# Prologue of the gated cross-attention/MoE kernel: K-projection copies divided between the Vector and Scalar engines, and the Vector engine's batch-0 sequence rewritten

A Trainium2 kernel in raw Bass, reviewed for correctness before it was run.

## The reference

~~~python
import numpy as np
import jax
import jax.numpy as jnp
def _softmax(x, axis=-1):
    return jax.nn.softmax(x, axis=axis)
def _gelu(x):
    return jax.nn.gelu(x, approximate=True)
def _silu(x):
    return jax.nn.silu(x)
def _sigmoid(x):
    return jax.nn.sigmoid(x)
def _layernorm(x, axis=-1, eps=1e-05):
    m = jnp.mean(x, axis=axis, keepdims=True)
    v = jnp.var(x, axis=axis, keepdims=True)
    return (x - m) / jnp.sqrt(v + eps)
def _scatter_add(tgt, idx, src, axis=0):
    return tgt.at[idx].add(src)
def _segment_sum(src, seg, n):
    return jax.ops.segment_sum(src, seg, n)
kernel_name = 'mk_flamingo_gated_d1_seqx_r8_5c7a4e'
def setup_inputs(seed: int=0):
    np.random.seed(seed)
    _w = jnp.asarray
    def _rec_inputs():
        import jax
        import jax.numpy as jnp
        _rk = jax.random.key(seed)
        x = 0.5 + 0.2887 * jax.random.normal(jax.random.fold_in(_rk, 1), (4, 256, 256), jnp.float32)
        _lenS = 256 - jax.random.randint(jax.random.fold_in(_rk, 7), (4,), 0, max(1, 256 // 4) + 1, jnp.int32)
        _lenS2 = 256 - jax.random.randint(jax.random.fold_in(_rk, 8), (4,), 0, max(1, 256 // 4) + 1, jnp.int32)
        _ctx_512P = jax.random.normal(jax.random.fold_in(_rk, 11), (4, 16, 64), jnp.float32)
        _ctx_512c = jax.random.dirichlet(jax.random.fold_in(_rk, 511), 0.3 * jnp.ones((16,), jnp.float32), (4, 256))
        _ctx_512t = jnp.einsum('bsk,bkd->bsd', _ctx_512c, _ctx_512P)
        _ctx_512t = _ctx_512t * jax.lax.rsqrt(jnp.mean(jnp.square(_ctx_512t)) + 1e-12) * 0.953939
        ctx_512 = -0.000392918 + 0.999932 * (_ctx_512t + 0.3 * jax.random.normal(jax.random.fold_in(_rk, 611), (4, 256, 64), jnp.float32))
        _g = jax.random.normal(jax.random.fold_in(_rk, 9001), (2, 1), jnp.float32)
        _g = jnp.sign(_g) * jnp.maximum(jnp.abs(_g), 1.0) + (_g == 0) * 1.0
        g_xattn = _g[0]
        g_ffn = _g[1]
        return (x, ctx_512, g_xattn, g_ffn)
    x, ctx_512, g_xattn, g_ffn = _rec_inputs()
    def _L0_xattn_setup():
        import jax, jax.numpy as jnp
        import numpy as np
        B, N, D = (16, 256, 64)
        H = 4
        TOP_K_RATIO = 0.3
        key = jax.random.key(seed)
        k1, k2, k3, k4 = jax.random.split(key, 4)
        h = jax.random.normal(k1, (B, N, D), dtype=jnp.float32)
        adj_raw = jax.random.uniform(k2, (B, N, N), dtype=jnp.float32)
        lim = 1.0 / np.sqrt(D)
        Wq = jax.random.uniform(k3, (D, D), minval=-lim, maxval=lim, dtype=jnp.float32)
        Wk = jax.random.uniform(k4, (D, D), minval=-lim, maxval=lim, dtype=jnp.float32)
        gamma_raw = jnp.float32(-0.85)
        return {'h': h, 'adj_raw': adj_raw, 'Wq': Wq, 'Wk': Wk, 'gamma_raw': gamma_raw}
    _L0_xattn_all = _L0_xattn_setup()
    _L0_xattn_in = {k: v for k, v in _L0_xattn_all.items() if k in ('Wq', 'Wk', 'gamma_raw')}
    del _L0_xattn_all
    def _L0_ffn_setup():
        import jax, jax.numpy as jnp
        import numpy as np
        B, S, H = (2, 128, 256)
        E, K = (8, 2)
        I = 176
        IS = 704
        WSCALE = 0.02
        key = jax.random.key(seed)
        ks = jax.random.split(key, 9)
        f32 = jnp.float32
        return {'hidden_states': jax.random.normal(ks[0], (B, S, H), dtype=f32), 'gate_w': jax.random.normal(ks[1], (E, H), dtype=f32) * WSCALE, 'w_gate': jax.random.normal(ks[2], (E, H, I), dtype=f32) * WSCALE, 'w_up': jax.random.normal(ks[3], (E, H, I), dtype=f32) * WSCALE, 'w_down': jax.random.normal(ks[4], (E, I, H), dtype=f32) * WSCALE, 'sw_gate': jax.random.normal(ks[5], (H, IS), dtype=f32) * WSCALE, 'sw_up': jax.random.normal(ks[6], (H, IS), dtype=f32) * WSCALE, 'sw_down': jax.random.normal(ks[7], (IS, H), dtype=f32) * WSCALE, 'shared_gate_w': jax.random.normal(ks[8], (H, 1), dtype=f32) * WSCALE}
    _L0_ffn_all = _L0_ffn_setup()
    _L0_ffn_in = {k: v for k, v in _L0_ffn_all.items() if k in ('gate_w', 'w_gate', 'w_up', 'w_down', 'sw_gate', 'sw_up', 'sw_down', 'shared_gate_w')}
    del _L0_ffn_all
    return {'x': x, 'ctx_512': ctx_512, 'g_xattn': g_xattn, 'g_ffn': g_ffn, 'L0_xattn_Wq': _L0_xattn_in['Wq'], 'L0_xattn_Wk': _L0_xattn_in['Wk'], 'L0_xattn_gamma_raw': _L0_xattn_in['gamma_raw'], 'L0_ffn_gate_w': _L0_ffn_in['gate_w'], 'L0_ffn_w_gate': _L0_ffn_in['w_gate'], 'L0_ffn_w_up': _L0_ffn_in['w_up'], 'L0_ffn_w_down': _L0_ffn_in['w_down'], 'L0_ffn_sw_gate': _L0_ffn_in['sw_gate'], 'L0_ffn_sw_up': _L0_ffn_in['sw_up'], 'L0_ffn_sw_down': _L0_ffn_in['sw_down'], 'L0_ffn_shared_gate_w': _L0_ffn_in['shared_gate_w']}
def reference(x, ctx_512, g_xattn, g_ffn, L0_xattn_Wq, L0_xattn_Wk, L0_xattn_gamma_raw, L0_ffn_gate_w, L0_ffn_w_gate, L0_ffn_w_up, L0_ffn_w_down, L0_ffn_sw_gate, L0_ffn_sw_up, L0_ffn_sw_down, L0_ffn_shared_gate_w):
    import jax
    import jax.numpy as jnp
    def _L0_xattn_ref(h, adj_raw, Wq, Wk, gamma_raw):
        import jax, jax.numpy as jnp
        import numpy as np
        B, N, D = (16, 256, 64)
        H = 4
        TOP_K_RATIO = 0.3
        b, n, dm = h.shape
        d = dm // H
        Q = (h @ Wq.T).reshape(b, n, H, d).transpose(0, 2, 1, 3)
        K = (h @ Wk.T).reshape(b, n, H, d).transpose(0, 2, 1, 3)
        sim = jnp.einsum('bhnd,bhmd->bnm', Q, K) / (jnp.sqrt(jnp.float32(d)) * H)
        k = max(1, int(n * TOP_K_RATIO))
        topk_vals = jax.lax.top_k(sim, k)[0]
        threshold = topk_vals[:, :, -1:]
        sparse_mask = (sim >= threshold).astype(sim.dtype)
        A_learned = jax.nn.sigmoid(sim) * sparse_mask
        A_learned = (A_learned + jnp.swapaxes(A_learned, -1, -2)) * 0.5
        gamma = jax.nn.sigmoid(gamma_raw)
        return (1.0 - gamma) * adj_raw + gamma * A_learned
    def _L0_ffn_ref(hidden_states, gate_w, w_gate, w_up, w_down, sw_gate, sw_up, sw_down, shared_gate_w):
        import jax, jax.numpy as jnp
        import numpy as np
        B, S, H = (2, 128, 256)
        E, K = (8, 2)
        I = 176
        IS = 704
        WSCALE = 0.02
        x = hidden_states
        logits = jnp.einsum('bsh,eh->bse', x, gate_w)
        probs = jax.nn.softmax(logits, axis=-1)
        top_w, top_i = jax.lax.top_k(probs, K)
        top_w = top_w / jnp.sum(top_w, axis=-1, keepdims=True)
        onehot = jax.nn.one_hot(top_i, E, dtype=x.dtype)
        combine = jnp.einsum('bsk,bske->bse', top_w, onehot)
        g = jnp.einsum('bsh,ehi->besi', x, w_gate)
        u = jnp.einsum('bsh,ehi->besi', x, w_up)
        h = jax.nn.silu(g) * u
        expert_out = jnp.einsum('besi,eih->besh', h, w_down)
        moe_out = jnp.einsum('besh,bse->bsh', expert_out, combine)
        sh = jax.nn.silu(x @ sw_gate) * (x @ sw_up)
        shared_out = sh @ sw_down
        shared_gate = jax.nn.sigmoid(x @ shared_gate_w)
        return moe_out + shared_out * shared_gate
    x = x + jnp.tanh(g_xattn[0]) * _L0_xattn_ref(ctx_512, _layernorm(x, axis=-1), L0_xattn_Wq, L0_xattn_Wk, L0_xattn_gamma_raw)
    x = x + jnp.tanh(g_ffn[0]) * _L0_ffn_ref(_layernorm(x, axis=-1), L0_ffn_gate_w, L0_ffn_w_gate, L0_ffn_w_up, L0_ffn_w_down, L0_ffn_sw_gate, L0_ffn_sw_up, L0_ffn_sw_down, L0_ffn_shared_gate_w)
    return x
_drawn_inputs = setup_inputs
def setup_inputs(seed=0):
    import zlib
    import numpy as np
    out = dict(_drawn_inputs(seed))
    spreads = {}
    factors = {'L0_ffn_gate_w': 6.78,
     'L0_ffn_w_gate': 5.976,
     'L0_ffn_w_up': 5.918,
     'L0_ffn_w_down': 5.914,
     'L0_ffn_sw_gate': 4.158,
     'L0_ffn_sw_up': 4.136,
     'L0_ffn_sw_down': 4.135,
     'L0_ffn_shared_gate_w': 8.0}
    for name, (base, spread) in spreads.items():
        noise = np.random.default_rng([zlib.crc32(name.encode()), seed]).standard_normal(out[name].shape)
        drawn = base * np.exp(spread * noise) if base else spread * noise
        out[name] = jnp.asarray(drawn.astype(out[name].dtype))
    for name, factor in factors.items():
        out[name] = (out[name] * factor).astype(out[name].dtype)
    return out
~~~

## The kernel before

This version failed with a data race:

~~~text
RaceCondition: Single-core race (core 0)
WRITE(adj) without proper synchronization with prior op READ(adj) which is DVE instruction #49, but this WRITE is only synchronized with DVE instructions through #48.
Prior Instruction I-2172 : DVE TensorScalarPtr wait:S[base_done]>=2 out=[dt.float32@xs_set:[[2048, 128], [1, 512]]] in=[dt.float32@adj_set:[[512, 128], [1, 512]], dt.float32@coef_set+2:[[4, 128], [1, 1]], dt.float32@xs_set:[[2048, 128], [1, 512]]] op0=AluOpType.mult reverse0=False op1=AluOpType.add reverse1=False apply_transpose=False is_tensor_scalar_addr=False is_scalar_tensor_tensor=True is_tensor_tensor_scan=False negate_second_output=False  update:S[x2a_done]++1
Current Instruction I-2181 : DVE TensorScalarPtr wait:S[topk_step]>=37 out=[dt.float32@adj_set:[[512, 128], [1, 256]]] in=[dt.float32@sim_set:[[512, 128], [1, 256]], dt.float32@top8_set+3:[[16, 128], [1, 1]], dt.float32@th1_set:[[512, 128], [1, 256]]] op0=AluOpType.is_ge reverse0=False op1=AluOpType.mult reverse1=False apply_transpose=False is_tensor_scalar_addr=False is_scalar_tensor_tensor=True is_tensor_tensor_scan=False negate_second_output=False  update:S[adj_done]++1
~~~

~~~python
from contextlib import ExitStack
import concourse.bass as bass
from concourse import mybir
ALU = mybir.AluOpType
ACT = mybir.ActivationFunctionType
F32 = mybir.dt.float32
F32R = mybir.dt.float32r
U32 = mybir.dt.uint32
P = 128
NB, NTOK, D, DC = 4, 256, 256, 64
KD = D // P
E, EI, SI = 8, 176, 704
MOE_CH = E * EI // P
CHUNKS = (E * EI + SI) // P
TAIL = E * EI + SI - CHUNKS * P
PAIRS = CHUNKS // 2
SLOTS = PAIRS + 1
TOPK = int(NTOK * 0.3)
ROUNDS = (TOPK + 7) // 8
EPS = 1e-5
CW = 10
CB_WRITES = (MOE_CH + 1) // 2
BIG = 3.0e38
assert 2 * PAIRS == CHUNKS and TAIL == 64 and NTOK == 2 * P
PIECE = 1024
PIECES = []
for _q in range(CHUNKS // 4):
    PIECES += [("gu", 4 * _q), ("gu", 4 * _q + 2), ("wd", 4 * _q)]
PIECES += [("tail", CHUNKS)]
C_IOTA, C_HALF, C_SCAL, C_GW = P, P + 8, P + 9, P + 12
CONST = C_GW + KD * CW
WCOLS = PIECE * (len(PIECES) - 1) + 512
RING = 5
WARM = 8
EARLY = 7
def gu_at(chunk):
    n = PIECES.index(("tail", CHUNKS) if chunk == CHUNKS else ("gu", chunk - chunk % 2))
    return n, n * PIECE + (0 if chunk == CHUNKS else 512 * (chunk % 2))
def wd_at(chunk):
    n = PIECES.index(("tail", CHUNKS) if chunk == CHUNKS else ("wd", chunk - chunk % 4))
    return n, n * PIECE + (256 if chunk == CHUNKS else 256 * (chunk % 4))
def build(nc, x, qk_in, sel, const, wpack, out):
    x_v = x.rearrange("b (r p) d -> p (b r) d", p=P)
    out_v = out.rearrange("b (r p) d -> p (b r) d", p=P)
    NSLOT = NB * SLOTS
    with ExitStack() as ctx:
        def sb(name, shape, dt=F32):
            return ctx.enter_context(nc.sbuf_tensor(name, shape, dt))
        def sem(name):
            return ctx.enter_context(nc.semaphore(name))
        def bank(name):
            return ctx.enter_context(nc.psum_tensor(name, [P, 512], F32))
        gate_ps = [bank("gate0"), bank("gate1")]
        up_ps = [bank("up0"), bank("up1")]
        cb_ps = bank("cb")
        down_ps = [bank("down0"), bank("down1")]
        misc_ps = bank("misc")
        xs = sb("xs", [P, 2 * NB, D])
        qk_sb = sb("qk_sb", [DC, 2 * DC + NB * NTOK])
        w_qk = qk_sb[:, 0:2 * DC]
        ctxT = qk_sb[:, 2 * DC:]
        qT = sb("qT", [DC, NB * NTOK])
        kT = sb("kT", [DC, NB * NTOK])
        const_sb = sb("const_sb", [P, CONST])
        ident = const_sb[:, 0:P]
        iota8 = const_sb[:, C_IOTA:C_IOTA + 8]
        minus_half = const_sb[:, C_HALF:C_HALF + 1]
        scal_sb = const_sb[:, C_SCAL:C_SCAL + 3]
        gw_raw = const_sb[:, C_GW:C_GW + KD * CW]
        idle = sb("idle", [P, 512], mybir.dt.bfloat16)
        tscal = sb("tscal", [P, 3])
        coef = sb("coef", [P, 4])
        c_res, c_adj, c_ffn = coef[:, 1:2], coef[:, 2:3], tscal[:, 1:2]
        gw_hi = sb("gw_hi", [P, KD * CW], F32R)
        gw_lo = sb("gw_lo", [P, KD * CW], F32R)
        sel_raw = sb("sel_raw", [2 * CW, MOE_CH * P])
        sel_r = sb("sel_r", [2 * CW, MOE_CH * P], F32R)
        shared_w = sb("shared_w", [P, NB, 2])
        raw = sb("raw", [P, RING, PIECE])
        w_hi = sb("w_hi", [P, WCOLS], F32R)
        w_lo = sb("w_lo", [P, WCOLS], F32R)
        sim = sb("sim", [P, 2, NTOK])
        work = sb("work", [P, 2, NTOK])
        top8 = sb("top8", [P, 2, 8])
        th1 = sb("th1", [P, 2, NTOK])
        adj = sb("adj", [P, 2, NTOK])
        st1 = sb("st1", [P, 2, 6])
        mv1 = sb("mv1", [P, NB, 2, 2])
        ln1 = sb("ln1", [P, NB, 4, 2])
        st2 = sb("st2", [P, 2, 6])
        mv2 = sb("mv2", [P, 2, 2])
        rs2 = sb("rs2", [P, 2, 2])
        y = sb("y", [P, 2, D])
        yT_hi = sb("yT_hi", [P, NB, 2 * NTOK], F32R)
        yT_lo = sb("yT_lo", [P, NB, 2 * NTOK], F32R)
        lg = sb("lg", [P, 2, CW])
        lmax = sb("lmax", [P, 2, 8])
        lidx = sb("lidx", [P, 2, 8], U32)
        lidf = sb("lidf", [P, 2, 8])
        dz = sb("dz", [P, 2, 2])
        tdz = sb("tdz", [P, 2, 2])
        wts = sb("wts", [P, 2, 3])
        pick = sb("pick", [P, 2, 8])
        comb = sb("comb", [P, 2, CW])
        comb_split = sb("comb_split", [P, 2, 2 * CW])
        cT = sb("cT", [2 * CW, NB * NTOK], F32R)
        act_in = sb("act_in", [P, 1])
        act_out = sb("act_out", [P, 1])
        silu_sb = sb("silu_sb", [P, 2, 512])
        h32 = sb("h32", [P, 2, 512])
        h_hi = sb("h_hi", [P, 3, 512], F32R)
        h_lo = sb("h_lo", [P, 3, 512], F32R)
        comb_hi = sb("comb_hi", [P, 2, CW], F32R)
        qk0_in, ctx_in, sel_in, const_in = (sem(n) for n in ("qk0_in", "ctx_in", "sel_in", "const_in"))
        x_in = [sem(f"x_in{b}") for b in range(NB)]
        raw_in = [sem(f"raw_in{s}") for s in range(RING)]
        out_sent = sem("out_sent")
        qk_ready, sim_ready, adjT_ready, yT_ready, logit_ready, cT_ready = (sem(n) for n in (
            "qk_ready", "sim_ready", "adjT_ready", "yT_ready", "logit_ready", "cT_ready"))
        gu_ready, cb_ready, down_done = sem("gu_ready"), sem("cb_ready"), sem("down_done")
        tscal_done, q_copied, sim_copied, tanh_done, th1_done, base_done, sel_done = (sem(n) for n in (
            "tscal_done", "q_copied", "sim_copied", "tanh_done", "th1_done", "base_done", "sel_done"))
        yhi_done, tdz_done, cT_copied, silu_done, hhi_done, whi_done = (sem(n) for n in (
            "yhi_done", "tdz_done", "cT_copied", "silu_done", "hhi_done", "whi_done"))
        zeroed, xstat_step, mv1_done, topk_step, adj_done, x2a_done, x2_done = (sem(n) for n in (
            "zeroed", "xstat_step", "mv1_done", "topk_step", "adj_done", "x2a_done", "x2_done"))
        stat2_step, mv2_done, y_done, ylo_done, route_step, dz_done, comb_done = (sem(n) for n in (
            "stat2_step", "mv2_done", "y_done", "ylo_done", "route_step", "dz_done", "comb_done"))
        t2_done, hid_done, moe_added, out_done, k_copied, shared_done = (sem(n) for n in (
            "t2_done", "hid_done", "moe_added", "out_done", "k_copied", "shared_done"))
        gw_split, coef_step, ln1_step, ln1_done = (sem(n) for n in (
            "gw_split", "coef_step", "ln1_step", "ln1_done"))
        rs2_step, rs2_done, wlo_done, hlo_done = (sem(n) for n in (
            "rs2_step", "rs2_done", "wlo_done", "hlo_done"))
        def sim_bank(b, r):
            return down_ps[1][:, 0:NTOK] if b == 0 and r == 1 else misc_ps[:, r * NTOK:(r + 1) * NTOK]
        def qk_bank(b):
            return (up_ps[1], gate_ps[0], gate_ps[1], up_ps[0])[b]
        def hidden_made(eng, s):
            if s % SLOTS < CB_WRITES:
                eng.wait_ge(hid_done, s // SLOTS * CB_WRITES + s % SLOTS + 1)
            else:
                eng.wait_ge(t2_done, s + 1)
        block = ctx.enter_context(nc.Block())
        @block.sync
        def _(sp):
            first = 2 * DC + NTOK
            sp.dma_start(qk_sb[:, 0:first], qk_in[:, 0:first]).then_inc(qk0_in, 16)
            for n in range(len(PIECES)):
                if n >= RING:
                    sp.wait_ge(wlo_done, n - RING + 1)
                w = min(PIECE, WCOLS - n * PIECE)
                sp.dma_start(raw[:, n % RING, 0:w], wpack[:, n * PIECE:n * PIECE + w]).then_inc(raw_in[n % RING], 16)
                if n == 0:
                    sp.dma_start(qk_sb[:, first:], qk_in[:, first:]).then_inc(ctx_in, 16)
                if n < NB:
                    b = n
                    sp.dma_start(xs[:, 2 * b:2 * b + 2, :], x_v[:, 2 * b:2 * b + 2, :]).then_inc(x_in[b], 16)
            for i in range(2 * NB):
                sp.wait_ge(out_done, i + 1)
                sp.dma_start(out_v[:, i, :], xs[:, i, :]).then_inc(out_sent, 16)
            sp.wait_ge(out_sent, 16 * 2 * NB)
        @block.tensor
        def _(pe):
            def query_key(b, ps):
                pe.matmul(ps[:, 0:NTOK], w_qk, ctxT[:, b * NTOK:(b + 1) * NTOK],
                          start=True, stop=True).then_inc(qk_ready, 1)
            def similarity(b):
                pe.wait_ge(q_copied, b + 1)
                pe.wait_ge(k_copied, b + 1)
                for r in range(2):
                    i = 2 * b + r
                    pe.matmul(sim_bank(b, r), qT[:, i * P:(i + 1) * P], kT[:, b * NTOK:(b + 1) * NTOK],
                              start=True, stop=True).then_inc(sim_ready, 1)
            def transpose_adj(b):
                pe.wait_ge(adj_done, 2 * (b + 1))
                for r in range(2):
                    for c in range(2):
                        last = pe.transpose(misc_ps[:, r * NTOK + c * P:r * NTOK + (c + 1) * P],
                                            adj[:, c, r * P:(r + 1) * P], ident)
                last.then_inc(adjT_ready, 1)
            def transpose_y(b):
                pe.wait_ge(y_done, 2 * (b + 1))
                for k in range(KD):
                    for r in range(2):
                        last = pe.transpose(misc_ps[:, k * NTOK + r * P:k * NTOK + (r + 1) * P],
                                            y[:, r, k * P:(k + 1) * P], ident)
                last.then_inc(yT_ready, 1)
            def logits(b):
                pe.wait_ge(yhi_done, b + 1)
                pe.wait_ge(ylo_done, b + 1)
                pe.wait_ge(gw_split, 2)
                for r in range(2):
                    for k in range(KD):
                        at = slice(k * NTOK + r * P, k * NTOK + (r + 1) * P)
                        gk = slice(k * CW, (k + 1) * CW)
                        for n, (a, w) in enumerate(((yT_hi, gw_hi), (yT_hi, gw_lo), (yT_lo, gw_hi))):
                            last = pe.matmul(misc_ps[:, r * CW:(r + 1) * CW], a[:, b, at], w[:, gk],
                                             start=(k == 0 and n == 0), stop=(k == KD - 1 and n == 2))
                last.then_inc(logit_ready, 1)
            def transpose_comb(b):
                pe.wait_ge(comb_done, b + 1)
                for r in range(2):
                    last = pe.transpose(misc_ps[0:2 * CW, r * P:(r + 1) * P], comb_split[:, r, :], ident)
                last.then_inc(cT_ready, 1)
            def gate_up(s):
                g, m = s // SLOTS, s % SLOTS
                if m == 0:
                    pe.wait_ge(yhi_done, g + 1)
                    pe.wait_ge(ylo_done, g + 1)
                if s >= 2:
                    pe.wait_ge(silu_done, s - 1)
                    pe.wait_ge(t2_done, s - 1)
                chunks = (2 * m, 2 * m + 1) if m < PAIRS else (CHUNKS,)
                for q, c in enumerate(chunks):
                    n, col = gu_at(c)
                    if g == 0:
                        pe.wait_ge(whi_done, n + 1)
                        pe.wait_ge(wlo_done, n + 1)
                    for half, dst in enumerate((gate_ps, up_ps) if m < PAIRS else (gate_ps,)):
                        for k in range(KD):
                            wk = slice(col + (half * KD + k) * P, col + (half * KD + k + 1) * P)
                            yk = slice(k * NTOK, (k + 1) * NTOK)
                            for t, (w, a) in enumerate(((w_hi, yT_hi), (w_hi, yT_lo), (w_lo, yT_hi))):
                                last = pe.matmul(dst[s % 2][:, q * NTOK:(q + 1) * NTOK], w[:, wk], a[:, g, yk],
                                                 start=(k == 0 and t == 0), stop=(k == KD - 1 and t == 2))
                last.then_inc(gu_ready, 1)
            def spread_c(s):
                g, m = s // SLOTS, s % SLOTS
                if m >= CB_WRITES:
                    return
                if m == 0:
                    pe.wait_ge(cT_copied, g + 1)
                    pe.wait_ge(sel_done, 1)
                if s >= 1:
                    pe.wait_ge(hid_done, g * CB_WRITES + m)
                for j in range(2 * m, min(2 * m + 2, MOE_CH)):
                    q = j % 2
                    last = pe.matmul(cb_ps[:, q * NTOK:(q + 1) * NTOK], sel_r[:, j * P:(j + 1) * P],
                                     cT[:, g * NTOK:(g + 1) * NTOK], start=True, stop=True)
                last.then_inc(cb_ready, 1)
            def down(s):
                g, m = s // SLOTS, s % SLOTS
                pe.wait_ge(hhi_done, s + 1)
                pe.wait_ge(hlo_done, s + 1)
                if m == 0 and g >= 1:
                    pe.wait_ge(moe_added, g)
                if m == MOE_CH // 2 and g >= 1:
                    pe.wait_ge(out_done, 2 * g)
                chunks = (2 * m, 2 * m + 1) if m < PAIRS else (CHUNKS,)
                for q, c in enumerate(chunks):
                    n, col = wd_at(c)
                    if g == 0:
                        pe.wait_ge(whi_done, n + 1)
                        pe.wait_ge(wlo_done, n + 1)
                    rows = slice(0, P) if c < CHUNKS else slice(P - TAIL, P)
                    wc = slice(col, col + D)
                    for r in range(2):
                        at = slice(q * NTOK + r * P, q * NTOK + (r + 1) * P)
                        for t, (h, w) in enumerate(((h_hi, w_hi), (h_hi, w_lo), (h_lo, w_hi))):
                            last = pe.matmul(down_ps[c >= MOE_CH][:, r * D:(r + 1) * D], h[rows, s % 3, at], w[rows, wc],
                                             start=(c in (0, MOE_CH) and r == 0 and t == 0),
                                             stop=(c in (MOE_CH - 1, CHUNKS) and t == 2),
                                             skip_group_check=True)
                last.then_inc(down_done, 1)
            pe.wait_ge(zeroed, 1)
            for _ in range(WARM):
                pe.matmul(gate_ps[0][:, :], idle[:, 0:P], idle[:, :], start=True, stop=True)
            pe.wait_ge(qk0_in, 16)
            query_key(0, qk_bank(0))
            similarity(0)
            pe.wait_ge(const_in, 16)
            transpose_adj(0)
            pe.wait_ge(ctx_in, 16)
            for b in range(1, NB):
                query_key(b, qk_bank(b))
            pe.wait_ge(x2_done, 1)
            similarity(1)
            pe.wait_ge(sim_copied, 4)
            transpose_y(0)
            logits(0)
            pe.wait_ge(q_copied, NB)
            pe.wait_ge(k_copied, NB)
            for s in range(NSLOT):
                g, m = s // SLOTS, s % SLOTS
                gate_up(s)
                if m == 0:
                    transpose_comb(g)
                if m == 5 and g + 1 < NB:
                    pe.wait_ge(cT_copied, g + 1)
                    transpose_adj(g + 1)
                if m == 6 and g + 2 < NB:
                    pe.wait_ge(x2_done, g + 2)
                    similarity(g + 2)
                if m == 7 and g + 1 < NB:
                    if g + 2 < NB:
                        pe.wait_ge(sim_copied, 2 * (g + 3))
                    transpose_y(g + 1)
                if m == 8 and g + 1 < NB:
                    logits(g + 1)
                if s >= 2:
                    down(s - 2)
                spread_c(s)
            down(NSLOT - 2)
            down(NSLOT - 1)
        @block.scalar
        def _(act):
            def weights_hi(n):
                w = min(PIECE, WCOLS - n * PIECE)
                act.wait_ge(raw_in[n % RING], 16 * (n // RING + 1))
                act.activation(w_hi[:, n * PIECE:n * PIECE + w], raw[:, n % RING, 0:w], ACT.Copy).then_inc(whi_done, 1)
            def copy_q(b):
                act.wait_ge(qk_ready, b + 1)
                act.activation(qT[:, b * NTOK:(b + 1) * NTOK], qk_bank(b)[0:DC, 0:NTOK], ACT.Copy).then_inc(q_copied, 1)
            def copy_sim(b):
                if b >= 1:
                    act.wait_ge(adj_done, 2 * b)
                for r in range(2):
                    act.wait_ge(sim_ready, 2 * b + r + 1)
                    act.activation(sim[:, r, :], sim_bank(b, r), ACT.Copy).then_inc(sim_copied, 1)
                act.wait_ge(sim_copied, 2 * b + 2)
                act.activation(th1[:, :, :], sim[:, :, :], ACT.Tanh, scale=1.0 / 32).then_inc(tanh_done, 1)
                act.wait_ge(tanh_done, b + 1)
                act.activation(th1[:, :, :], th1[:, :, :], ACT.Copy, bias=1.0).then_inc(th1_done, 1)
            def residual_base(b):
                act.wait_ge(ln1_done, b + 1)
                for r in range(2):
                    act.activation(xs[:, 2 * b + r, :], xs[:, 2 * b + r, :], ACT.Identity,
                                   bias=ln1[:, b, 3, r:r + 1], scale=ln1[:, b, 2, r:r + 1]).then_inc(base_done, 1)
            def split_y(b):
                act.wait_ge(yT_ready, b + 1)
                act.activation(yT_hi[:, b, :], misc_ps[:, :], ACT.Copy).then_inc(yhi_done, 1)
            def silu(s):
                act.wait_ge(gu_ready, s + 1)
                if s >= 2:
                    act.wait_ge(t2_done, s - 1)
                if s % SLOTS < PAIRS:
                    act.activation(silu_sb[:, s % 2, :], gate_ps[s % 2][:, :], ACT.Silu).then_inc(silu_done, 1)
                else:
                    act.activation(silu_sb[P - TAIL:P, s % 2, 0:NTOK], gate_ps[s % 2][0:TAIL, 0:NTOK],
                                   ACT.Silu).then_inc(silu_done, 1)
            def hidden_hi(s):
                hidden_made(act, s)
                if s >= 3:
                    act.wait_ge(down_done, s - 2)
                rows, cols = (slice(0, P), 512) if s % SLOTS < PAIRS else (slice(P - TAIL, P), NTOK)
                act.activation(h_hi[rows, s % 3, 0:cols], h32[rows, s % 2, 0:cols], ACT.Copy).then_inc(hhi_done, 1)
            act.wait_ge(zeroed, 2)
            act.activation(act_out[:, :], act_in[:, :], ACT.Silu)
            copy_q(0)
            copy_sim(0)
            act.wait_ge(const_in, 16)
            act.activation(tscal[:, 0:2], scal_sb[:, 0:2], ACT.Tanh).then_inc(tscal_done, 1)
            act.activation(tscal[:, 2:3], scal_sb[:, 2:3], ACT.Tanh, scale=0.5).then_inc(tscal_done, 1)
            for n in range(EARLY):
                weights_hi(n)
                if n == 2:
                    residual_base(0)
                if n == 4:
                    act.wait_ge(sel_in, 16)
                    act.activation(sel_r[:, :], sel_raw[:, :], ACT.Copy).then_inc(sel_done, 1)
            for b in range(1, NB):
                copy_q(b)
            copy_sim(1)
            split_y(0)
            residual_base(1)
            for s in range(NSLOT):
                g, m = s // SLOTS, s % SLOTS
                if m == 0:
                    act.wait_ge(dz_done, g + 1)
                    act.activation(tdz[:, :, :], dz[:, :, :], ACT.Tanh, scale=0.5).then_inc(tdz_done, 1)
                silu(s)
                if m == 0:
                    act.wait_ge(cT_ready, g + 1)
                    act.activation(cT[:, g * NTOK:(g + 1) * NTOK], misc_ps[0:2 * CW, 0:NTOK], ACT.Copy).then_inc(cT_copied, 1)
                if g == 0 and EARLY + m < len(PIECES):
                    weights_hi(EARLY + m)
                if m == 3 and g >= 1 and g + 1 < NB:
                    residual_base(g + 1)
                if m == 6 and g + 2 < NB:
                    copy_sim(g + 2)
                if m == 7 and g + 1 < NB:
                    split_y(g + 1)
                hidden_hi(s)
        @block.vector
        def _(dve):
            def stats(tile, st, mv, step, done, count):
                for r in range(2):
                    dve.bn_stats(st[:, r, :], tile[:, r, :]).then_inc(step, 1)
                for r in range(2):
                    dve.wait_ge(step, 2 * count + r + 1)
                    dve.bn_aggr(mv[:, r, :], st[:, r, :]).then_inc(done, 1)
            def x_stats(b):
                dve.wait_ge(x_in[b], 16)
                if b >= 1:
                    dve.wait_ge(mv1_done, 2 * b)
                stats(xs[:, 2 * b:2 * b + 2, :], st1, mv1[:, b, :, :], xstat_step, mv1_done, b)
            def topk_rounds(b, first, end):
                def follow(n):
                    if n >= 2:
                        dve.wait_ge(topk_step, n - 1)
                for k in range(first, end):
                    n = b * (4 * ROUNDS - 2) + 4 * k
                    for r in range(2):
                        if k == 0:
                            dve.wait_ge(sim_copied, 2 * b + r + 1)
                        follow(n + r)
                        dve.max(top8[:, r, :], (sim if k == 0 else work)[:, r, :]).then_inc(topk_step, 1)
                    if k < ROUNDS - 1:
                        for r in range(2):
                            follow(n + 2 + r)
                            dve.match_replace(work[:, r, :], top8[:, r, :], (sim if k == 0 else work)[:, r, :],
                                              -BIG).then_inc(topk_step, 1)
            def adjacency(b):
                kth = TOPK - 8 * (ROUNDS - 1) - 1
                dve.wait_ge(th1_done, b + 1)
                if b >= 1:
                    dve.wait_ge(adjT_ready, b)
                for r in range(2):
                    dve.wait_ge(topk_step, (b + 1) * (4 * ROUNDS - 2) - 1 + r)
                    dve.scalar_tensor_tensor(adj[:, r, :], sim[:, r, :], top8[:, r, kth:kth + 1], th1[:, r, :],
                                             ALU.is_ge, ALU.mult).then_inc(adj_done, 1)
                dve.wait_ge(adj_done, 2 * (b + 1))
                dve.wait_ge(base_done, 2 * (b + 1))
                xb = xs[:, 2 * b:2 * b + 2, :]
                dve.scalar_tensor_tensor(xb, adj[:, :, :], c_adj, xb, ALU.mult, ALU.add).then_inc(x2a_done, 1)
            def finish_x2(b):
                xb = xs[:, 2 * b:2 * b + 2, :]
                dve.wait_ge(x2a_done, b + 1)
                dve.wait_ge(adjT_ready, b + 1)
                dve.scalar_tensor_tensor(xb, misc_ps[:, :].rearrange("p (r n) -> p r n", r=2), c_adj, xb,
                                         ALU.mult, ALU.add).then_inc(x2_done, 1)
                dve.wait_ge(x2_done, b + 1)
                stats(xb, st2, mv2, stat2_step, mv2_done, b)
            def normalise(b):
                dve.wait_ge(rs2_done, b + 1)
                if b >= 1:
                    dve.wait_ge(yT_ready, b)
                for r in range(2):
                    dve.tensor_scalar(y[:, r, :], xs[:, 2 * b + r, :], mv2[:, r, 0:1], rs2[:, 1, r:r + 1],
                                      ALU.subtract, ALU.mult).then_inc(y_done, 1)
            def y_lo(b):
                dve.wait_ge(yhi_done, b + 1)
                dve.tensor_tensor(yT_lo[:, b, :], misc_ps[:, :], yT_hi[:, b, :].bitcast(F32),
                                  ALU.subtract).then_inc(ylo_done, 1)
            ROUTE = 15
            def route_first(b):
                n = b * ROUTE
                dve.wait_ge(logit_ready, b + 1)
                dve.tensor_copy(lg[:, :, :], misc_ps[:, 0:2 * CW].rearrange("p (r e) -> p r e", r=2)).then_inc(route_step, 1)
                dve.wait_ge(route_step, n + 1)
                for r in range(2):
                    dve.max(lmax[:, r, :], lg[:, r, 0:E]).then_inc(route_step, 1)
                dve.wait_ge(route_step, n + 3)
                dve.tensor_tensor(dz[:, :, 0:1], lmax[:, :, 0:1], lmax[:, :, 1:2], ALU.subtract).then_inc(route_step, 1)
                dve.wait_ge(route_step, n + 4)
                dve.tensor_copy(dz[:, :, 1:2], lg[:, :, E:E + 1]).then_inc(dz_done, 1)
                for r in range(2):
                    dve.max_index(lidx[:, r, :], lmax[:, r, :], lg[:, r, 0:E]).then_inc(route_step, 1)
                dve.wait_ge(route_step, n + 6)
                dve.tensor_copy(lidf[:, :, :], lidx[:, :, :]).then_inc(route_step, 1)
            def route_second(b):
                n = b * ROUTE + 7
                dve.wait_ge(tdz_done, b + 1)
                dve.tensor_scalar(wts[:, :, 0:2], tdz[:, :, :], 0.5, 0.5, ALU.mult, ALU.add).then_inc(route_step, 1)
                dve.tensor_scalar(wts[:, :, 2:3], tdz[:, :, 0:1], -0.5, 0.5, ALU.mult, ALU.add).then_inc(route_step, 1)
                dve.wait_ge(route_step, n + 2)
                for r in range(2):
                    dve.tensor_scalar(pick[:, r, :], iota8, lidf[:, r, 0:1], wts[:, r, 0:1],
                                      ALU.is_equal, ALU.mult).then_inc(route_step, 1)
                    dve.tensor_scalar(comb[:, r, 0:E], iota8, lidf[:, r, 1:2], wts[:, r, 2:3],
                                      ALU.is_equal, ALU.mult).then_inc(route_step, 1)
                dve.tensor_scalar(shared_w[:, b, :], wts[:, :, 1], c_ffn, None, ALU.mult).then_inc(shared_done, 1)
                dve.wait_ge(route_step, n + 6)
                dve.tensor_tensor(comb[:, :, 0:E], comb[:, :, 0:E], pick[:, :, :], ALU.add).then_inc(route_step, 1)
                dve.wait_ge(route_step, n + 7)
                dve.tensor_copy(comb_hi[:, :, :], comb[:, :, :]).then_inc(route_step, 1)
                dve.wait_ge(route_step, n + 8)
                if b >= 1:
                    dve.wait_ge(cT_ready, b)
                dve.tensor_copy(comb_split[:, :, 0:CW], comb_hi[:, :, :].bitcast(F32))
                dve.tensor_tensor(comb_split[:, :, CW:2 * CW], comb[:, :, :], comb_hi[:, :, :].bitcast(F32),
                                  ALU.subtract).then_inc(comb_done, 1)
            def hidden(s):
                g, m = s // SLOTS, s % SLOTS
                rows, cols, up = (slice(0, P), 512, up_ps) if m < PAIRS else (slice(P - TAIL, P), NTOK, gate_ps)
                dve.wait_ge(silu_done, s + 1)
                if s >= 2:
                    dve.wait_ge(hlo_done, s - 1)
                h = h32[rows, s % 2, 0:cols]
                dve.tensor_tensor(h, silu_sb[rows, s % 2, 0:cols], up[s % 2][rows, 0:cols], ALU.mult).then_inc(t2_done, 1)
                if m >= CB_WRITES:
                    return
                dve.wait_ge(t2_done, s + 1)
                dve.wait_ge(cb_ready, g * CB_WRITES + m + 1)
                moe = h32[:, s % 2, 0:NTOK * min(2, MOE_CH - 2 * m)]
                dve.tensor_tensor(moe, moe, cb_ps[:, 0:moe.shape[1]], ALU.mult).then_inc(hid_done, 1)
            def add_moe(b):
                xb = xs[:, 2 * b:2 * b + 2, :]
                dve.wait_ge(down_done, SLOTS * b + MOE_CH // 2 + 1)
                dve.scalar_tensor_tensor(xb, down_ps[0][:, :].rearrange("p (r n) -> p r n", r=2), c_ffn, xb,
                                         ALU.mult, ALU.add).then_inc(moe_added, 1)
            def add_shared(b):
                dve.wait_ge(moe_added, b + 1)
                dve.wait_ge(shared_done, b + 1)
                dve.wait_ge(down_done, SLOTS * (b + 1))
                for r in range(2):
                    xr = xs[:, 2 * b + r, :]
                    dve.scalar_tensor_tensor(xr, down_ps[1][:, r * D:(r + 1) * D], shared_w[:, b, r:r + 1], xr,
                                             ALU.mult, ALU.add).then_inc(out_done, 1)
            dve.memset(idle[:, :], 0.0).then_inc(zeroed, 1)
            dve.memset(act_in[:, :], 0.0).then_inc(zeroed, 1)
            dve.memset(comb[:, :, :], 0.0).then_inc(zeroed, 1)
            for b in range(NB):
                if b == 1:
                    x_stats(0)
                    topk_rounds(0, 0, ROUNDS)
                    adjacency(0)
                dve.wait_ge(qk_ready, b + 1)
                dve.tensor_copy(kT[:, b * NTOK:(b + 1) * NTOK], qk_bank(b)[DC:2 * DC, 0:NTOK]).then_inc(k_copied, 1)
            adjacency(0)
            finish_x2(0)
            normalise(0)
            y_lo(0)
            x_stats(1)
            dve.wait_ge(zeroed, 3)
            for s in range(NSLOT):
                g, m = s // SLOTS, s % SLOTS
                b = g + 1
                if m == 0:
                    route_first(g)
                    if b < NB:
                        topk_rounds(b, 0, 1)
                    route_second(g)
                    if b < NB:
                        topk_rounds(b, 1, 2)
                if b < NB:
                    if 1 <= m <= 4:
                        topk_rounds(b, 2 * m, 2 * m + 2)
                    if m == 5:
                        adjacency(b)
                    if m == 6:
                        finish_x2(b)
                    if m == 7:
                        normalise(b)
                    if m == 8:
                        y_lo(b)
                        if b + 1 < NB:
                            x_stats(b + 1)
                hidden(s)
                if m == 2 and g >= 1:
                    add_shared(g - 1)
                if m == SLOTS - 1:
                    add_moe(g)
            add_shared(NB - 1)
        @block.gpsimd
        def _(pool):
            def ln1_coefficients(b):
                v = ln1[:, b, :, :]
                n = 4 * b
                pool.wait_ge(mv1_done, 2 * (b + 1))
                pool.tensor_scalar(v[:, 0, :], mv1[:, b, :, 1], EPS, None, ALU.add).then_inc(ln1_step, 1)
                pool.wait_ge(ln1_step, n + 1)
                pool.tensor_tensor(v[:, 1, :], v[:, 0, :], half_col, ALU.pow).then_inc(ln1_step, 1)
                pool.wait_ge(ln1_step, n + 2)
                pool.tensor_scalar(v[:, 1, :], v[:, 1, :], c_res, None, ALU.mult).then_inc(ln1_step, 1)
                pool.wait_ge(ln1_step, n + 3)
                pool.tensor_scalar(v[:, 2, :], v[:, 1, :], 1.0, None, ALU.add)
                pool.tensor_tensor(v[:, 3, :], v[:, 1, :], mv1[:, b, :, 0], ALU.mult).then_inc(ln1_step, 1)
                pool.wait_ge(ln1_step, n + 4)
                pool.tensor_scalar(v[:, 3, :], v[:, 3, :], -1.0, None, ALU.mult).then_inc(ln1_done, 1)
            def rstd2(b):
                pool.wait_ge(mv2_done, 2 * (b + 1))
                pool.tensor_scalar(rs2[:, 0, :], mv2[:, :, 1], EPS, None, ALU.add).then_inc(rs2_step, 1)
                pool.wait_ge(rs2_step, b + 1)
                pool.tensor_tensor(rs2[:, 1, :], rs2[:, 0, :], half_col, ALU.pow).then_inc(rs2_done, 1)
            def weights_lo(n):
                w = min(PIECE, WCOLS - n * PIECE)
                cols = slice(n * PIECE, n * PIECE + w)
                pool.wait_ge(whi_done, n + 1)
                pool.tensor_tensor(w_lo[:, cols], raw[:, n % RING, 0:w], w_hi[:, cols].bitcast(F32),
                                   ALU.subtract).then_inc(wlo_done, 1)
            def hidden_lo(s):
                rows, cols = (slice(0, P), 512) if s % SLOTS < PAIRS else (slice(P - TAIL, P), NTOK)
                pool.wait_ge(hhi_done, s + 1)
                if s % SLOTS == PAIRS:
                    pool.wait_ge(hlo_done, s)
                pool.tensor_tensor(h_lo[rows, s % 3, 0:cols], h32[rows, s % 2, 0:cols],
                                   h_hi[rows, s % 3, 0:cols].bitcast(F32), ALU.subtract).then_inc(hlo_done, 1)
                if s % SLOTS == PAIRS:
                    pool.wait_ge(hlo_done, s + 1)
            half_col = minus_half.to_broadcast([P, 2])
            pool.dma_start(const_sb[:, :], const).then_inc(const_in, 16)
            pool.dma_start(sel_raw[:, :], sel).then_inc(sel_in, 16)
            pool.wait_ge(tscal_done, 2)
            pool.tensor_scalar(coef[:, 3:4], tscal[:, 2:3], 0.125, 0.125, ALU.mult, ALU.add).then_inc(coef_step, 1)
            pool.tensor_scalar(coef[:, 0:1], tscal[:, 2:3], -0.5, 0.5, ALU.mult, ALU.add).then_inc(coef_step, 1)
            pool.wait_ge(coef_step, 2)
            pool.tensor_tensor(coef[:, 2:3], coef[:, 3:4], tscal[:, 0:1], ALU.mult).then_inc(coef_step, 1)
            pool.tensor_tensor(coef[:, 1:2], coef[:, 0:1], tscal[:, 0:1], ALU.mult).then_inc(coef_step, 1)
            pool.wait_ge(coef_step, 4)
            ln1_coefficients(0)
            pool.tensor_copy(gw_hi[:, :], gw_raw).then_inc(gw_split, 1)
            pool.wait_ge(gw_split, 1)
            pool.tensor_tensor(gw_lo[:, :], gw_raw, gw_hi[:, :].bitcast(F32), ALU.subtract).then_inc(gw_split, 1)
            for n in range(EARLY):
                weights_lo(n)
                if n == EARLY - 2:
                    rstd2(0)
            ln1_coefficients(1)
            for s in range(NSLOT):
                g, m = s // SLOTS, s % SLOTS
                if g == 0 and EARLY + m < len(PIECES):
                    weights_lo(EARLY + m)
                if m == 1 and g >= 1 and g + 1 < NB:
                    ln1_coefficients(g + 1)
                if m == 6 and g + 1 < NB:
                    rstd2(g + 1)
                hidden_lo(s)
_SHAPE = (NB, NTOK, D)
def kernel(x, ctx_512, g_xattn, g_ffn, L0_xattn_Wq, L0_xattn_Wk, L0_xattn_gamma_raw, L0_ffn_gate_w, L0_ffn_w_gate,
           L0_ffn_w_up, L0_ffn_w_down, L0_ffn_sw_gate, L0_ffn_sw_up, L0_ffn_sw_down, L0_ffn_shared_gate_w):
    import numpy as np
    import concourse.bacc as bacc
    from concourse.bass_utils import run_bass_kernel_spmd
    f = np.float32
    a = np.asarray
    gate = np.concatenate([a(L0_ffn_w_gate).transpose(1, 0, 2).reshape(D, E * EI), a(L0_ffn_sw_gate)], axis=1)
    up = np.concatenate([a(L0_ffn_w_up).transpose(1, 0, 2).reshape(D, E * EI), a(L0_ffn_sw_up)], axis=1)
    down = np.concatenate([a(L0_ffn_w_down).reshape(E * EI, D), a(L0_ffn_sw_down)], axis=0)
    whole = CHUNKS * P
    gu = np.stack([gate[:, :whole], up[:, :whole]]).reshape(2, KD, P, CHUNKS, P).transpose(2, 3, 0, 1, 4)
    wd = down[:whole].reshape(CHUNKS, P, D).transpose(1, 0, 2)
    wpack = np.zeros((P, WCOLS), f)
    for n, (kind, c) in enumerate(PIECES):
        at = n * PIECE
        if kind == "gu":
            wpack[:, at:at + PIECE] = gu[:, c:c + 2].reshape(P, PIECE)
        elif kind == "wd":
            wpack[:, at:at + PIECE] = wd[:, c:c + 4].reshape(P, PIECE)
        else:
            both = np.concatenate([gate[:, whole:], up[:, whole:]], axis=1)
            wpack[:, at:at + 256] = both.reshape(KD, P, P).transpose(1, 0, 2).reshape(P, KD * P)
            wpack[P - TAIL:, at + 256:at + 512] = down[whole:]
    const = np.zeros((P, CONST), f)
    const[:, 0:P] = np.eye(P, dtype=f)
    const[:, C_IOTA:C_IOTA + 8] = np.arange(8, dtype=f)
    const[:, C_HALF] = -0.5
    for n, v in enumerate((g_xattn, g_ffn, L0_xattn_gamma_raw)):
        const[:, C_SCAL + n] = a(v).reshape(-1)[0]
    gw = const[:, C_GW:].reshape(P, KD, CW)
    gw[:, :, 0:E] = a(L0_ffn_gate_w).T.reshape(KD, P, E).transpose(1, 0, 2)
    gw[:, :, E] = a(L0_ffn_shared_gate_w).reshape(KD, P).T
    const[:, C_GW:] = gw.reshape(P, KD * CW)
    sel = np.zeros((2, CW, MOE_CH * P), f)
    sel[:, np.arange(E * EI) // EI, np.arange(E * EI)] = 1
    arrays = {
        "x": np.ascontiguousarray(x),
        "qk_in": np.concatenate([a(L0_xattn_Wq).T, a(L0_xattn_Wk).T,
                                 a(ctx_512).transpose(2, 0, 1).reshape(DC, NB * NTOK)], axis=1),
        "sel": sel.reshape(2 * CW, MOE_CH * P),
        "const": const,
        "wpack": wpack,
    }
    nc = bacc.Bacc("TRN2", target_bir_lowering=False, num_devices=1)
    aps = [nc.dram_tensor(n, v.shape, mybir.dt.from_np(v.dtype), kind="ExternalInput").ap() for n, v in arrays.items()]
    out = nc.dram_tensor("out", _SHAPE, F32, kind="ExternalOutput").ap()
    build(nc, *aps, out)
    r = run_bass_kernel_spmd(nc, [arrays], core_ids=[0])
    return r.results[0]["out"]
~~~

## The change

The change makes the Vector engine's prologue a single straight run for batch 0: K copy, layer-norm statistics, top-k, adjacency, residual update. The K copies for batches 1 to 3 go to the Scalar engine, directly behind the matching Q copies. `adjacency(0)` is therefore issued once, and the Vector engine no longer handles later batches' projections while batch 0 is on the critical path. The `k_copied` semaphore keeps its meaning: a value of b+1 says that K for batches 0..b is in `kT`.

~~~diff
--- before.py
+++ after.py
@@ -311,8 +311,10 @@
                 act.activation(w_hi[:, n * PIECE:n * PIECE + w], raw[:, n % RING, 0:w], ACT.Copy).then_inc(whi_done, 1)
             def copy_q(b):
                 act.wait_ge(qk_ready, b + 1)
                 act.activation(qT[:, b * NTOK:(b + 1) * NTOK], qk_bank(b)[0:DC, 0:NTOK], ACT.Copy).then_inc(q_copied, 1)
+            def copy_k(b):
+                act.activation(kT[:, b * NTOK:(b + 1) * NTOK], qk_bank(b)[DC:2 * DC, 0:NTOK], ACT.Copy).then_inc(k_copied, 1)
             def copy_sim(b):
                 if b >= 1:
                     act.wait_ge(adj_done, 2 * b)
                 for r in range(2):
@@ -360,8 +362,9 @@
                     act.wait_ge(sel_in, 16)
                     act.activation(sel_r[:, :], sel_raw[:, :], ACT.Copy).then_inc(sel_done, 1)
             for b in range(1, NB):
                 copy_q(b)
+                copy_k(b)
             copy_sim(1)
             split_y(0)
             residual_base(1)
             for s in range(NSLOT):
@@ -510,15 +513,12 @@
                                              ALU.mult, ALU.add).then_inc(out_done, 1)
             dve.memset(idle[:, :], 0.0).then_inc(zeroed, 1)
             dve.memset(act_in[:, :], 0.0).then_inc(zeroed, 1)
             dve.memset(comb[:, :, :], 0.0).then_inc(zeroed, 1)
-            for b in range(NB):
-                if b == 1:
-                    x_stats(0)
-                    topk_rounds(0, 0, ROUNDS)
-                    adjacency(0)
-                dve.wait_ge(qk_ready, b + 1)
-                dve.tensor_copy(kT[:, b * NTOK:(b + 1) * NTOK], qk_bank(b)[DC:2 * DC, 0:NTOK]).then_inc(k_copied, 1)
+            dve.wait_ge(qk_ready, 1)
+            dve.tensor_copy(kT[:, 0:NTOK], qk_bank(0)[DC:2 * DC, 0:NTOK]).then_inc(k_copied, 1)
+            x_stats(0)
+            topk_rounds(0, 0, ROUNDS)
             adjacency(0)
             finish_x2(0)
             normalise(0)
             y_lo(0)
~~~

## The check

The check is the build for the chip, then a run in the instruction-level simulator with its race detector on. The run must end, and the outputs must be finite and agree with the reference within bounds. The ways it can end:

A. it passes
B. a data race: two accesses to the same memory (SBUF, PSUM or DRAM) that nothing orders, a PSUM bank conflict among them
C. a semaphore race: a wait that different increments can meet, or an increment or clear that is not ordered with a wait and can change what the wait sees
D. deadlock or hang: instructions wait on each other for ever, whether the build finds the cycle, the simulator stops, or the run times out
E. NaN or inf turns up in an output or on the way
F. wrong values: finite, but they differ from the reference by more than the check allows
G. a read of memory that was never written or still holds another tile's data, or an access out of bounds
H. the build refuses the kernel: no space, an operand or instruction that the hardware rules do not allow, or a check of the builder such as low-precision accumulation
I. the chip stops the program with an error

## The review, before the run

**The reported race.** `adjacency(0)` was issued twice, and the second write of `adj` was not ordered after the x2a read. It is now issued once. Counts are again 2 `adj_done` and 1 `x2a_done` per batch, which `copy_sim` (`adj_done, 2 * b`) and `transpose_adj` (`2 * (b + 1)`) need. The next write of `adj` is in `adjacency(1)`. It follows `finish_x2(0)`, which waits `x2a_done`, and it waits `adjT_ready` itself.

**`k_copied`, now incremented by two engines.** DVE adds 1 and ACT adds 3, so the total is 4 and `wait_ge(k_copied, NB)` is met. ACT's first increment needs `qk_ready` >= 2. PE issues `query_key(1)` only after `similarity(0)` has waited `k_copied` >= 1. DVE's increment and that PE wait therefore both precede any ACT increment, and value b+1 has one meaning.

**`copy_k` operands.** It has no wait of its own, but `copy_q(b)` just before it on ACT waits `qk_ready, b + 1`. It reads PSUM partitions 64–127 and writes SBUF partitions 0–63. The tail `silu` already shifts partitions on ACT. Each batch writes its own columns of `kT`, and `similarity(b)` waits both copies.

**Projection banks.** `up_ps[1]`, `gate_ps[0]`, `gate_ps[1]` and `up_ps[0]` are reused by `gate_up(0)` and `gate_up(1)`, after PE waits `q_copied` and `k_copied` at 4. In batch 0, ACT and DVE read different quadrants of one bank. Later batches use ACT alone.

**Deadlock.**
- ACT reaches `copy_q(1)` after `weights_hi(6)`, which needs `wlo_done` >= 2 for its ring slot. Pool gives that before it blocks in `rstd2(0)`.
- `rstd2(0)` needs `finish_x2(0)`, hence `base_done` (ACT, after piece 2) and `adjT_ready` (PE, before `query_key(1)`).
- `similarity(1)` needs `x2_done` 1 and the copies for batch 1. No cycle.

**DVE ordering without the removed `qk_ready` waits.**
- - `top8` and `work`: `topk_step` makes 38 steps per batch (ROUNDS = 10), and `follow` covers each dependency between these steps.
- The first `max` of batch b waits `sim_copied`, which follows `adj_done` 2b on ACT.
- `st1` is covered by `mv1_done`. `mv2` and `rs2` are covered through `rs2_done` and `yhi_done`.
- Routing makes 7 + 8 = 15 steps, equal to `ROUTE`.

**Main loop, 36 slots.**
- `h32`, `h_hi`/`h_lo` and `silu_sb` are guarded by `hlo_done`, `down_done` and `t2_done`.
- `cb_ps` makes 6 fills per batch against `hid_done`.
- `down_ps[0]` and `down_ps[1]` are guarded by `moe_added` and `out_done`. `add_moe` waits slot count 9b+6 and `add_shared` waits 9(b+1).
- Only the first matmul in each `down_ps` bank sets start, so row block 1 finds its written-bits clear and overwrites.
- All 13 weight pieces are loaded by m = 5, before the slots that use them.

**Uninitialised reads and numerics.** In `silu_sb`, `h32`, `h_hi` and `h_lo` the tail slot touches only rows 64–127 and 256 columns, all written. `comb` is zeroed first. Coefficients work out: raw/32 in tanh gives sigmoid(sim), and 0.25·gamma covers the two halves. Rank 76 is index 3 of round ten. Hi/lo splitting keeps near-fp32 products.

**Least trusted place: `sim_bank` for b >= 1.** Both row blocks sit in `misc_ps`. ACT may copy columns 0:256 on `sim_ready` 2b+1 while PE still writes columns 256:512 of the same bank. The bytes are disjoint, so there is no data hazard. The Trainium skill's PSUM page nevertheless counts two engines in one bank and quadrant as a collision. Batch 0 avoids it by using `down_ps[1]`.

For b = 1, ACT now has six PSUM copies before `copy_sim(1)`, so it probably arrives after both matmuls. In later batches nothing orders the two. The earlier run stopped before `similarity(1)`, so it gives no evidence here. A byte-level detector accepts this; a bank-level one would not. The per-row counts (`sim_copied, 4` and `2 * (g + 3)`) run through the whole design, which suggests this copying is long-standing.

Chances: A 0.66, B 0.21, C 0.04, D 0.03, E 0.01, F 0.02, G 0.01, H 0.01, I 0.01.

Forecast: A

## The result

The version failed with a data race.

~~~text
PsumBankConflict: PSUM bank conflict (core 0): Activation READ(misc) and the earlier PE WRITE(misc) both use PSUM bank 7, partitions 0-31, and nothing orders them: the earlier instruction is PE instruction #20 and engine Activation is only synchronized with PE instructions through #19. Two engines may not access one 2048-byte PSUM bank within the same 32-partition quadrant at the same time, reads included and whether or not their bytes overlap (here partitions 0-127 on PE and 0-127 on Activation): the bank is one single-ported RAM per partition and the hardware does not arbitrate. On trn2 the NEFF runs to completion and NRT reports TRAINIUM_NC_ERROR_TYPE_PSUM_COLLISION (NRT_EXEC_COMPLETED_WITH_ERR, code 1004), a colliding read can return corrupted data and a colliding Activation or DVE write is mostly dropped; measured for every pairing of a PE write, an Activation read or write and a DVE read or write in one block, clean across quadrants and across banks. Order the two with a semaphore wait, or put them on different banks. (neuron-cc's scheduler fences such pairs, in a pass concourse does not run; Tile serializes the accesses to each PSUM bank.)
Prior Instruction I-127 :  PE Matmult out=[dt.float32@misc_set+256:[[512, 128], [1, 256]]] in=[dt.float32@kT_set+256:[[1024, 64], [1, 256]], dt.float32@qT_set+384:[[1024, 64], [1, 128]]] start_tensor_calc=True stop_tensor_calc=True tile_size=(64, 128) tile_position=(0, 0)  update:S[sim_ready]++1
Current Instruction I-1797 : ACT Activation wait:S[sim_ready]>=3 out=[dt.float32@sim_set:[[512, 128], [1, 256]]] in=[dt.float32@misc_set:[[512, 128], [1, 256]], 0, 1, 0] func=ActivationFunctionType.Copy  update:S[sim_copied]++1
~~~

## The repair

A later version passed the same check. Against the failing version:

~~~diff
--- before.py
+++ after.py
@@ -318,7 +318,7 @@
                 if b >= 1:
                     act.wait_ge(adj_done, 2 * b)
                 for r in range(2):
-                    act.wait_ge(sim_ready, 2 * b + r + 1)
+                    act.wait_ge(sim_ready, 2 * b + (r + 1 if b == 0 else 2))
                     act.activation(sim[:, r, :], sim_bank(b, r), ACT.Copy).then_inc(sim_copied, 1)
                 act.wait_ge(sim_copied, 2 * b + 2)
                 act.activation(th1[:, :, :], sim[:, :, :], ACT.Tanh, scale=1.0 / 32).then_inc(tanh_done, 1)
~~~

## Why

**The fault.** For b >= 1 both row blocks of the similarity go to one bank: `sim_bank` returns `misc_ps[:, r * NTOK:(r + 1) * NTOK]`. PE issues the two matmuls of `similarity(b)` back to back. Each ends in `.then_inc(sim_ready, 1)`, and no wait stands between them. On ACT, `copy_sim` waits `act.wait_ge(sim_ready, 2 * b + r + 1)`, which for r = 0 covers only the first matmul. ACT may then read columns 0:256 of the bank while PE writes columns 256:512.

**The arithmetic.** The operands name the trip. The PE instruction reads `kT_set+256`, so b = 1. It reads `qT_set+384` = 3·128, so i = 3 and r = 1. It writes `misc_set+256`.

Its number can be counted in the PE program:
- 8 warm-up matmuls are #1–#8.
- `query_key(0)` is #9 and `similarity(0)` is #10–#11.
- The four transposes of `transpose_adj(0)` are #12–#15.
- `query_key(1)` to `query_key(3)` are #16–#18.
- `similarity(1)` is #19 and #20.

`similarity(0)` leaves `sim_ready` at 2, #19 raises it to 3, and #20 raises it to 4. ACT's wait is `S[sim_ready]>=3`, that is 2·1 + 0 + 1. This is the tool's "only synchronized with PE instructions through #19" against #20.

The bytes are disjoint, but the rule goes by bank and 32-partition quadrant. Both accesses span partitions 0–127 of bank 7.

**Relation to the change.** The diff leaves `copy_sim`, `similarity` and `sim_bank` alone, so the fault was already in the earlier version. That version stopped at the second `adjacency(0)` on DVE. `similarity(1)` sits behind `pe.wait_ge(x2_done, 1)`, which only `finish_x2(0)`, later in DVE order, can satisfy. Issuing `adjacency(0)` once removed the old race and let the run reach this one. `copy_k`, the straightened DVE prologue and the `k_copied` counts take no part in the conflict.

**The repair.** The wait becomes `2 * b + (r + 1 if b == 0 else 2)`. For b = 1 both copies wait for 4, so #20 has completed before ACT reads the bank for batch 1. For b = 2 and 3 the values are 6 and 8. Batch 0 keeps r + 1, because its second block lies in `down_ps[1]`, another bank.

This is a real ordering, not a silenced check. It adds no cycle, since PE waits for nothing from ACT between the two matmuls. The other direction was already fenced: PE waits `sim_copied` 4, or `2 * (g + 3)`, before `transpose_y` writes `misc_ps`. The price is that the first copy can no longer overlap the second matmul. The later version with this line passed the same check.

**Not settled.** The message shows missing order; it does not show that the two accesses overlapped in time. Batches 2 and 3 have the same pattern, but the run stopped before reporting them.

## On a chip

Yes, if the two accesses overlap: the Trainium skill's PSUM page says a TensorE write and a ScalarE read in one bank and quadrant raise a collision error even on disjoint columns, and the read mostly returns wrong data, here in `sim` before the top-k. Whether ACT would in fact arrive while the second matmul is writing is shown by nothing above.

## The review in hindsight

The review named the exact place and mechanism, "`sim_bank` for b >= 1", with both column ranges and the bank rule, yet forecast A with B at 0.21. The wrong step was "it probably arrives after both matmuls". That replaces an ordering by a guess about timing, while the message says "nothing orders them". The closing remark that the per-row counts suggest the copying is "long-standing" was no evidence either: the review had itself noted that the earlier run stopped before `similarity(1)`.

It also left open whether the detector works by bytes or by banks, and settled that in favour of passing. The list of outcomes closes that doubt the other way, since B names a PSUM bank conflict, and the code shows the missing order. `2 * b + r + 1` is 3 for the first copy of batch 1, the second matmul makes the count 4, and no wait on either engine separates the two. The special case of `sim_bank` for batch 0, which puts its second block in another bank, was a further hint that per-row waits were safe only there. The rest of its checks, on `k_copied`, the projection banks and deadlock, met no contradiction in the run.

## What to carry to other kernels

For each PSUM bank, list every access by bank and 32-partition quadrant rather than by byte range, and require a semaphore order between any two engines, reads included. When two matmuls fill column halves of one bank in the same quadrants, each increments a semaphore and no wait stands between them, a consumer on another engine must wait for the second count before reading even the first half. A likely arrival time is not an order. After an early race is removed, treat all code behind the old stopping point as never run.
